# A change to a kernel

A Trainium2 kernel in raw Bass. Each change is traced through the code before it is run; then its result is given, and at the end why.

## The inputs

From the reference program:

~~~python
kernel_name = 'mk_decoder_preln_d1_seqx_r4_d9ed11'
~~~

The reference program's inputs, by name, type and shape:

~~~text
x: float32 [64, 128, 256]
ctx_1024: float32 [64, 128, 256]
L0_attn_qkv_w: float32 [256, 768]
L0_attn_qkv_b: float32 [768]
L0_attn_rq_w: float32 [256, 64]
L0_attn_rq_b: float32 [64]
L0_attn_rkv_w: float32 [256, 128]
L0_attn_rkv_b: float32 [128]
L0_attn_rout_w: float32 [64, 256]
L0_attn_rout_b: float32 [256]
L0_attn_out_w: float32 [256, 256]
L0_attn_out_b: float32 [256]
L0_attn_gl_w: float32 [16, 1]
L0_attn_gr_w: float32 [16, 1]
L0_xattn_Wq: float32 [256, 256]
L0_xattn_bq: float32 [256]
L0_xattn_Wk: float32 [256, 256]
L0_xattn_bk: float32 [256]
L0_xattn_Wv: float32 [256, 256]
L0_xattn_bv: float32 [256]
L0_xattn_gamma: float32 [256]
L0_xattn_beta: float32 [256]
L0_ffn_slot_init: float32 [64, 256]
L0_ffn_slot_scale: float32 [64, 1]
L0_ffn_w1: float32 [128, 512]
L0_ffn_b1: float32 [128]
L0_ffn_w2: float32 [64, 128]
L0_ffn_b2: float32 [64]
L0_ffn_gru_wih: float32 [768, 256]
L0_ffn_gru_whh: float32 [768, 256]
L0_ffn_gru_bih: float32 [768]
L0_ffn_gru_bhh: float32 [768]
L0_ffn_wv: float32 [256, 256]
L0_ffn_bv: float32 [256]
L0_ffn_wo: float32 [256, 256]
L0_ffn_bo: float32 [256]
L0_ffn_tau: float32 [1]
~~~

## The kernel

This version passes the check below. Parts that the changes do not touch are left out, as marked.

~~~python
from contextlib import ExitStack
import concourse.bass as bass
from concourse import mybir
F32 = mybir.dt.float32
BF16 = mybir.dt.bfloat16
ALU = mybir.AluOpType
ACT = mybir.ActivationFunctionType
AX = mybir.AxisListType
B, S, D = 64, 128, 256
C = D // 128
H, HD = 16, 16
LH, LAT = 4, S // 2
# ... lines 13 to 16 left out
PT = 2 * S
# ... lines 18 to 21 left out
SLOTS, TOPK = 64, 8
# ... lines 23 to 28 left out
class At:
    def __init__(self, i, off, by=2):
        self.i, self.off, self.by = i, off, by
    @property
    def row(self):
# ... lines 34 to 37 left out
    def back(self, k=1):
        return At(self.i, self.off - k, self.by)
# ... lines 40 to 45 left out
    def count(self, per, k):
        return self.i * (self.by * per) + (self.off * per + k)
    def turn(self, per, k):
        return self.i * (self.by // 2 * per) + (self.off // 2 * per + k)
def wait(eng, sem, value):
    if isinstance(value, int) and value <= 0:
        return
    eng.wait_ge(sem, value)
# ... lines 54 to 61 left out
def decoder(nc, a, out):
    with ExitStack() as ctx:
        def sem(name):
            return ctx.enter_context(nc.semaphore(name))
        def sb(name, shape, dt=F32):
            return ctx.enter_context(nc.sbuf_tensor(name, shape, dt))
        score_banks = ctx.enter_context(nc.psum_tensor("score_banks", [128, 4, 512], F32))
        bank = [score_banks[:, b, :] for b in range(4)]
        bank += [ctx.enter_context(nc.psum_tensor(f"bank{b}", [128, 512], F32)) for b in range(4, 8)]
        x_sb = sb("x_sb", [128, B, D])
        ident = sb("ident", [128, 128])
        ident_bf = sb("ident_bf", [128, 128], BF16)
        with ExitStack() as kept:
            cross = CrossWeights(nc, kept)
            with ExitStack() as scope:
                attentions(nc, scope, sem, a, bank, x_sb, ident, ident_bf, cross)
            slot_weights = SlotWeights(nc, kept, sem, a)
# ... lines 79 to 85 stand in the diff
            return scope.enter_context(nc.sbuf_tensor(name, shape, dt))
        G = 3 * D
        self.w1 = sb("w1", [128, 2 * C, 128])
        self.b1 = sb("b1", [128, 1])
        self.w2 = sb("w2", [128, SLOTS])
        self.b2 = sb("b2", [128, SLOTS])
# ... lines 92 to 99 left out
        self.b_o = sb("b_o", [128, D])
        self.slot_init = sb("slot_init", [128, D])
        self.slot_scale = sb("slot_scale", [128, 1])
        self.loaded = sem("f_weights_loaded")
# ... lines 104 to 109 left out
    def load(self, sp):
# ... lines 111 to 114 left out
        for k in range(2):
            half = slice(SLOTS * k, SLOTS * k + SLOTS)
            for tile, src in self.slot:
                sp.dma_start(tile[half, :], src).then_inc(self.loaded, 16)
class CrossWeights:
    def __init__(self, nc, scope):
        def sb(name, shape, dt=F32):
            return scope.enter_context(nc.sbuf_tensor(name, shape, dt))
# ... lines 123 to 135 left out
def attentions(nc, scope, sem, a, bank, x_sb, ident, ident_bf, cross):
    def sb(name, shape, dt=F32):
        return scope.enter_context(nc.sbuf_tensor(name, shape, dt))
# ... lines 139 to 163 left out
    xn = sb("xn", [128, 2, D])
# ... lines 165 to 204 left out
    x_bias = sb("x_bias", [128, 2, D])
# ... lines 206 to 208 left out
    pool_turn, sp_turn = sem("pool_turn"), sem("sp_turn")
    loaded, gate_loaded, cross_loaded = sem("weights_loaded"), sem("gate_weights_loaded"), sem("cross_weights_loaded")
    cross_made = sem("cross_consts_made")
    made, made_v = sem("consts_made_pool"), sem("consts_made_dve")
    def by_head(x):
        return x.rearrange("p (h n) -> p h n", n=HD + 1)
    with nc.Block() as block:
# ... lines 216 to 232 left out
        def _(sp):
            sp.dma_start(x_sb[:, 0:4, :], a["x"].rearrange("s p d -> p s d")[:, 0:4, :]).then_inc(loaded, 16)
# ... lines 235 to 248 left out
        def _(dve):
# ... lines 250 to 263 left out
            for w, g, products in terms:
                n = w.shape[1]
                nc.vector.tensor_tensor(products.rearrange("p c (h n) -> p c h n", n=HD), w[:, :, :, 0:HD],
                                        g[:].unsqueeze(1).unsqueeze(1).to_broadcast([128, n, H, HD]),
                                        ALU.mult).then_inc(made_v, 1)
            nc.vector.tensor_tensor(tmp[1][:, 1, :].rearrange("p (h n) -> p h n", n=HD),
                                    w_rout[:, 0:D].rearrange("p (h n) -> p h n", n=HD),
                                    gate_r[:].unsqueeze(1).to_broadcast([128, H, HD]), ALU.mult).then_inc(made_v, 1)
# ... lines 272 to 289 left out
            nc.vector.tensor_tensor(cross.b_k[:], cross.b_qk[:, 2:4].unsqueeze(1).to_broadcast([128, 2, 2]),
                                    cross.row_half[:].unsqueeze(2).to_broadcast([128, 2, 2]),
                                    ALU.mult).then_inc(cross_made, 1)
# ... lines 293 to 296 left out
        def _(pool):
# ... lines 298 to 315 left out
            nc.gpsimd.tensor_copy(ident_bf[:], ident[:]).then_inc(made, 1)
# ... lines 317 to 319 left out
    attn_phase(nc, sem, locals(), local=True)
def attn_phase(nc, sem, t, local):
    ph = 0 if local else 1
    P = "ab"[ph]
    a, bank, x_sb, ident, ident_bf = t["a"], t["bank"], t["x_sb"], t["ident"], t["ident_bf"]
    var_eps, minus_half, eps, pool_turn, sp_turn = (
# ... lines 326 to 328 left out
    (ctx_in, stats, moments, rstd, xn, xn_t, ctx_t, qk_f, qk_rest, qk_part, lat_f, lat_raw, lat_rest, lat_part) = (
        t[k] for k in ("ctx_in", "stats", "moments", "rstd", "xn", "xn_t", "ctx_t", "qk_f", "qk_rest", "qk_part",
                       "lat_f", "lat_raw", "lat_rest", "lat_part"))
# ... lines 332 to 337 left out
    (tmp, z_local, z_remote, gate_z, gate_t, gate, mix_t, x_bias, q_tok, lat_rows) = (
        t[k] for k in ("tmp", "z_local", "z_remote", "gate_z", "gate_t", "gate", "mix_t", "x_bias", "q_tok", "lat_rows"))
# ... lines 340 to 342 left out
    tr_bank, proj_bank, score_bank, av_bank, back_bank, out_bank = (
# ... lines 344 to 349 left out
    def s(name):
        return None if name in (only_context if local else only_local) else sem(f"{P}_{name}")
# ... lines 352 to 377 left out
    out_filled, xb_ready, x_done = s("out_filled"), s("xb_ready"), s("x_done")
# ... lines 379 to 386 left out
    with nc.Block() as block:
        @block.sync
        def _(sp):
            def load(at):
# ... lines 391 to 396 left out
                sp.dma_start(dst, source[:, bass.ds(at.row, 2), :]).then_inc(x_loaded[at.par], 16)
# ... lines 398 to 400 left out
            def step(at):
                p = at.par
                wait(sp, av_filled, at.count(GROUPS, -GROUPS))
                if at.off >= 2:
                    sp.sem_inc(sp_turn, 1)
# ... lines 406 to 409 left out
                for what, part in order:
                    if what != "lat" and part == 0:
                        wait(sp, q_ready if what == "q" else k_ready, at.count(1, 1))
# ... lines 413 to 444 left out
        def _(pe):
# ... lines 446 to 487 left out
            def project_lat(at):
                pe.wait_ge(q_ready, at.count(1, 1))
                project(proj_bank[0][:, 0:PT], lambda c: w_lat[:, c, :], xn_t).then_inc(lat_filled, 1)
# ... lines 491 to 599 left out
            def back(at, tt):
                pe.wait_ge(av_ready, at.count(2, tt + 1))
                if tt == 1:
                    pe.wait_ge(attn_ready, at.count(2, 1))
                elif local:
                    wait(pe, mixT_ready, at.count(1, 0))
                else:
                    qT = 2 if at.off + 1 < NPAIR or not isinstance(at.i, int) else 1
                    pe.wait_ge(qT_ready, at.count(1, qT))
                for g in range(4):
                    mm = pe.transpose(back_bank[:, 128 * g:128 * g + 128], av_t[tt][:, g, :], ident[:])
                mm.then_inc(back_filled, 1)
# ... lines 612 to 620 left out
            def project_out(at):
# ... lines 622 to 627 left out
                mm.then_inc(out_filled, 1)
# ... lines 629 to 669 left out
        def _(act):
            def copy_xn(at):
                act.wait_ge(xnT_filled, at.count(1, 1))
                wait(act, v_filled if local else q_filled, at.count(2 if local else 1, 0))
                nc.scalar.activation(xn_t[:].rearrange("p c t -> p (c t)"), tr_bank[:],
                                     ACT.Copy).then_inc(xnT_ready, 1)
            def copy_ctx(at):
                act.wait_ge(ctxT_filled, at.count(1, 1))
                wait(act, v_filled, at.count(2, 0))
                nc.scalar.activation(ctx_t.rearrange("p c t -> p (c t)"), out_bank[:],
                                     ACT.Copy).then_inc(ctxT_ready, 1)
            def step(at):
                prev, old, following = at.back(), at.back(2), at.back(-1)
                def copy_lat_t(tt):
                    act.wait_ge(lpT_filled, prev.count(2, tt + 1))
                    wait(act, lo_filled, prev.count(1, 0))
                    nc.scalar.activation(lat_pt[tt][:].rearrange("p h t -> p (h t)"), (tr_bank, out_bank)[tt][:],
                                         ACT.Copy).then_inc(lpT_ready, 1)
# ... lines 688 to 743 left out
                def exp(g):
# ... lines 745 to 1007 left out
        def _(pool):
# ... lines 1009 to 1017 left out
            def mask_weights(at, g):
                pool.wait_ge(exp_done, at.count(GROUPS, g + 1))
                pool.sem_inc(pool_turn, 1)
# ... lines 1021 to 1025 left out
            def bias_x(at):
                wait(pool, x_done, at.count(1, 0))
                nc.gpsimd.tensor_tensor(x_bias[:], x_pair(at), b_out[:].unsqueeze(1).to_broadcast([128, 2, D]),
                                        ALU.add).then_inc(xb_ready, 1)
# ... lines 1030 to 1034 left out
            def mix(at):
                pool.wait_ge(mix_step, at.count(2, 1))
                pool.wait_ge(gate_ready, at.count(1, 1))
                nc.gpsimd.tensor_tensor(heads(tmp[0]), heads(tmp[2]),
                                        gate[:].rearrange("p t h -> p (t h)").unsqueeze(2)
                                        .to_broadcast([128, 2 * H, HD]), ALU.mult).then_inc(mix_step, 1)
# ... lines 1041 to 1050 left out
            def scale_normed(at):
                pool.wait_ge(norm_ready, at.count(1, 1))
                nc.gpsimd.tensor_tensor(tmp[2][:], tmp[1][:], gamma[:].unsqueeze(1).to_broadcast([128, 2, D]),
                                        ALU.mult).then_inc(mix_step, 1)
# ... lines 1055 to 1059 left out
            def lat_weights(at):
                pool.wait_ge(lsum_step, at.count(3, 3))
                wait(pool, lpT_filled, at.count(2, 0))
                nc.gpsimd.tensor_tensor(
# ... lines 1064 to 1066 left out
                    .to_broadcast([128, 2 * LH, LAT, 2]), ALU.mult).then_inc(lp_ready, 1)
# ... lines 1068 to 1095 left out
def cross_attention(nc, scope, sem, a, score_banks, bank, x_sb, ident, ident_bf, cross, slot_weights):
    def sb(name, shape, dt=F32):
        return scope.enter_context(nc.sbuf_tensor("c_" + name, shape, dt))
    def s(name):
        return sem("c_" + name)
# ... lines 1101 to 1109 left out
    xn = sb("xn", [128, 2, D])
# ... lines 1111 to 1145 left out
    shift_step, x_done, pool_turn = s("shift_step"), s("x_done"), s("pool_turn")
# ... lines 1147 to 1150 left out
    with nc.Block() as block:
        @block.sync
        def _(sp):
            def load(at):
                wait(sp, ctxT_filled, at.count(1, -1))
                wait(sp, ctx_loaded[at.par], at.turn(16, 0))
                sp.dma_start(ctx_in[at.par][:], source[:, bass.ds(at.row, 2), :]).then_inc(ctx_loaded[at.par], 16)
# ... lines 1158 to 1164 left out
            sp.wait_ge(slot_weights.loaded, slot_weights.all_loaded)
# ... lines 1166 to 1268 left out
            def back(at, tt):
                pe.wait_ge(av_ready, at.count(2, tt + 1))
                if tt == 0:
                    pe.wait_ge(qT_ready, at.count(1, 2 if more(at) else 1))
                else:
                    pe.wait_ge(attn_ready, at.count(2, 1))
                for g in range(4):
                    mm = pe.transpose(back_bank[:, 128 * g:128 * g + 128], av_t[tt][:, g, :], ident[:])
                mm.then_inc(back_filled, 1)
# ... lines 1278 to 1313 left out
        def _(act):
            def copy_xn(at):
                act.wait_ge(xnT_filled, at.count(1, 1))
                wait(act, q_filled, at.count(1, 0))
                nc.scalar.activation(xn_t[:].rearrange("p c t -> p (c t)"), xT_bank[:],
                                     ACT.Copy).then_inc(xnT_ready, 1)
            def copy_ctx(at):
                act.wait_ge(ctxT_filled, at.count(1, 1))
                wait(act, v_filled, at.count(1, 0))
                nc.scalar.activation(ctx_t[:].rearrange("p c t -> p (c t)"), ctxT_bank[:],
                                     ACT.Copy).then_inc(ctxT_ready, 1)
            def evac_k(at):
                act.wait_ge(k_filled, at.count(1, 1))
                wait(act, sct_filled, at.count(2, -2))
                for half in range(2):
                    for e in range(2):
                        ins = nc.scalar.activation(k_z[at.par][half][:, e, :], k_bank[:, e * PT:e * PT + PT], ACT.Relu,
                                                   bias=cross.b_k[:, half, e:e + 1],
                                                   scale=cross.row_half[:, half:half + 1])
# ... lines 1333 to 1353 left out
            def copy_max(at, tt):
                act.wait_ge(maxT_filled, at.count(2, tt + 1))
                wait(act, sct_filled, at.count(2, tt - 1))
                nc.scalar.activation(max_t[:, tt, :], maxT_bank[:].bitcast(BF16)[:, 0:128],
                                     ACT.Copy).then_inc(maxT_ready, 1)
            def exp(at, tt):
                act.wait_ge(sct_filled, at.count(2, tt + 1))
                wait(act, av_filled, at.count(2, tt - 1))
                for g in range(4):
                    nc.scalar.activation(probs_t[tt][:, 4 * g:4 * g + 4, :].rearrange("p j q -> p (j q)"),
                                         score_banks[:, g, :], ACT.Exp, scale=SCALE).then_inc(exp_done, 1)
            def evac_av(at, tt):
                act.wait_ge(av_filled, at.count(2, tt + 1))
                wait(act, back_filled, at.count(2, tt - 1))
                nc.scalar.activation(av_t[tt][:].rearrange("p g t -> p (g t)"), av_bank[:],
                                     ACT.Copy).then_inc(av_ready, 1)
# ... lines 1370 to 1396 left out
        def _(dve):
# ... lines 1398 to 1431 left out
            def bias_v(at):
                dve.wait_ge(v_filled, at.count(1, 1))
                wait(dve, v_relu, at.count(1, 0))
                nc.vector.tensor_tensor(v_raw[:], v_bank[:].rearrange("p (t d) -> p t d", t=2),
                                        cross.b_v[:].unsqueeze(1).to_broadcast([128, 2, D]), ALU.add).then_inc(v_ready, 1)
            def normalise(at, tt):
# ... lines 1438 to 1441 left out
                nc.vector.reciprocal(inv[:, tt, :], sums[:, tt, :]).then_inc(sum_step, 1)
                dve.wait_ge(sum_step, at.count(4, 2 * tt + 2))
                wait(dve, sum_ready, at.count(1, 0))
                nc.vector.tensor_tensor(attn[:, tt, :].rearrange("p (h n) -> p h n", n=HD), src[:, :, 0:HD],
                                        inv[:, tt, :].unsqueeze(2).to_broadcast([128, H, HD]),
                                        ALU.mult).then_inc(attn_ready, 1)
# ... lines 1448 to 1501 left out
        def _(pool):
# ... lines 1503 to 1513 left out
            def mask_weights(at, tt):
                for g in range(4):
                    pool.wait_ge(exp_done, at.count(8, 4 * tt + g + 1))
                    pool.sem_inc(pool_turn, 1)
# ... lines 1518 to 1525 left out
            def scale_normed(at):
                pool.wait_ge(norm_ready, at.count(1, 1))
                nc.gpsimd.tensor_tensor(scaled[:], normed[:], cross.gamma[:].unsqueeze(1).to_broadcast([128, 2, D]),
                                        ALU.mult).then_inc(shift_step, 1)
# ... lines 1530 to 1545 left out
                    out_deviation(old)
                if second.real:
                    x_deviation(second)
# ... lines 1549 to 1555 stand in the diff
    PS = 2 * SLOTS
    NOT_CHOSEN = -3e38
    tau_abs = sb("tau_abs", [128, 1])
    inv_tau = sb("inv_tau", [128, 1])
    bv_cols = sb("bv_cols", [128, C, 128])
    slot0 = sb("slot0", [128, D])
    slot0_t = sb("slot0_t", [128, C, PS])
    mean_w = sb("mean_w", [SLOTS, 1])
    slot_mean = sb("slot_mean", [128, C])
    b1_all = sb("b1_all", [128, 1])
    h_gates = sb("h_gates", [128, G])
    rz_const = sb("rz_const", [128, 2 * D])
# ... lines 1568 to 1574 stand in the diff
    rstd = sb("f_rstd", [128, 2])
    minus_half = sb("f_minus_half", [128, 2])
    eps = sb("f_eps", [128, 2])
    XW = D + 1
    xn_all = sb("f_xn", [128, 4, 2, XW])
    xn = [xn_all[:, i, :, :] for i in range(4)]
    xn_t = sb("f_xn_t", [128, C, PT])
    h_t = sb("h_t", [128, PT])
    logits = sb("logits", [128, 2, SLOTS])
    top = sb("top", [128, 2, TOPK])
    rest = sb("rest", [128, 2, SLOTS])
    neg_top = sb("neg_top", [128, 2])
    expd = sb("expd", [128, 2, SLOTS])
# ... lines 1588 to 1596 stand in the diff
    gi_t = sb("gi_t", [128, C, PS])
    rz = sb("rz", [128, 2 * D])
    rz_t = sb("rz_t", [128, 2 * D])
# ... lines 1600 to 1602 left out
    n_out = sb("n_out", [128, D])
    h_n = sb("h_n", [128, D])
    z_hn = sb("z_hn", [128, D])
# ... lines 1606 to 1612 stand in the diff
        @block.vector
        def _(dve):
# ... lines 1615 to 1631 stand in the diff
            dve.wait_ge(prep_p, 2)
            nc.vector.tensor_copy(slot_mean[:], bank[1][:, 0:C]).then_inc(prep_v, 1)
            dve.wait_ge(prep_p, 3)
            nc.vector.tensor_tensor(b1_all[:], bank[2][:, 0:1], w.b1[:], ALU.add).then_inc(prep_v, 1)
# ... lines 1636 to 1653 stand in the diff
            for c in range(C):
# ... lines 1655 to 1661 stand in the diff
            for lo, hi, b in ((0, 512, 3), (512, G, 4)):
                for c in range(C):
                    mm = pe.matmul(bank[b][:, 0:hi - lo], slot0_t[:, c, :], w.w_hh[:, c, lo:hi], start=(c == 0), stop=(c == C - 1))
            mm.then_inc(prep_p, 1)
            for d in range(C):
                for c in range(C):
                    pe.matmul(bank[5][:, D * d:D * d + D], w.wv[:, c, 128 * d:128 * d + 128], w.wo[:, c, :],
                              start=(c == 0), stop=(c == C - 1), skip_group_check=True)
# ... lines 1670 to 1698 stand in the diff
            pairs(sp, step, LAST, by=BY)
            for k in range(2):
                sp.wait_ge(stored[k], 16 * (NPAIR // 2))
        @block.tensor
        def _(pe):
# ... lines 1704 to 1712 stand in the diff
                pe.wait_ge(hid_ready, at.count(1, 1))
                wait(pe, logit_ready, at.count(1, 0))
                for tt in range(2):
                    mm = pe.matmul(logit_bank[:, SLOTS * tt:SLOTS * tt + SLOTS], h_t[:, S * tt:S * tt + S], w.w2[:],
                                   start=True, stop=True, skip_group_check=True)
                mm.then_inc(logit_filled, 1)
            def transpose_x(at):
                pe.wait_ge(xn_ready, at.count(1, 1))
                wait(pe, xnT_ready, at.count(1, 0))
                for tt in range(2):
                    for c in range(C):
                        mm = pe.transpose(tr_bank[:, c * PT + tt * S:c * PT + tt * S + S],
                                          xn[at.off % BY][:, tt, 128 * c:128 * c + 128], ident[:])
                mm.then_inc(xnT_filled, 1)
# ... lines 1727 to 1732 stand in the diff
            def transpose_slots(at):
                pe.wait_ge(slot_ready, at.count(1, 1))
                wait(pe, val_ready, at.count(1, 0))
                for c in range(C):
                    mm = pe.transpose(new_bank[:, PS * c:PS * c + PS], slot_new[:, 128 * c:128 * c + 128], ident[:])
                mm.then_inc(newT_filled, 1)
            def slot_values(at):
                pe.wait_ge(newT_ready, at.count(1, 1))
# ... lines 1741 to 1756 stand in the diff
                for lo, hi, b in ((0, 2 * D, 0), (2 * D, G, 1)):
                    for c in range(C):
                        mm = pe.matmul(gate_bank[b][:, 0:hi - lo], gi_t[:, c, :], w.w_ih[:, c, lo:hi],
                                       start=(c == 0), stop=(c == C - 1))
# ... lines 1761 to 1776 stand in the diff
        @block.scalar
        def _(act):
            def copy_xn(at):
                act.wait_ge(xnT_filled, at.count(1, 1))
                wait(act, hid_filled, at.count(1, 0))
                nc.scalar.activation(xn_t[:].rearrange("p c t -> p (c t)"), tr_bank[:], ACT.Copy).then_inc(xnT_ready, 1)
            def copy_slots(at):
                act.wait_ge(newT_filled, at.count(1, 1))
                wait(act, val_filled, at.count(1, 0))
                nc.scalar.activation(slot_new_t[:].rearrange("p c n -> p (c n)"), new_bank[:, 0:C * PS],
                                     ACT.Copy).then_inc(newT_ready, 1)
            def gelu(at):
                act.wait_ge(hid_filled, at.count(1, 1))
# ... lines 1790 to 1799 stand in the diff
                nc.scalar.activation(gi_t[:].rearrange("p c n -> p (c n)"), in_bank[:, 0:C * PS],
                                     ACT.Copy).then_inc(giT_ready, 1)
            def exp(at):
                act.wait_ge(negtop_ready, at.count(1, 1))
                wait(act, alpha_ready, at.count(2, 0))
                for tt in range(2):
                    ins = nc.scalar.activation(expd[:, tt, :], logits[:, tt, :], ACT.Exp, bias=neg_top[:, tt:tt + 1])
                ins.then_inc(exp_ready, 1)
            def gates(at):
                act.wait_ge(rz_ready, at.count(1, 1))
                wait(act, slot_ready, at.count(1, 0))
                nc.scalar.activation(rz_t[:], rz[:], ACT.Tanh, scale=0.5).then_inc(rz_tanh, 1)
            def candidate(at):
                act.wait_ge(n_in_ready, at.count(1, 1))
# ... lines 1814 to 1821 stand in the diff
        @block.vector
        def _(dve):
            def x_rows(at, tt):
                return x_sb[:, bass.ds(at.row + tt, 1), :].rearrange("p s d -> p (s d)")
# ... lines 1826 to 1833 left out
            def norm_scale(at):
                dve.wait_ge(ln_scaled, at.count(1, 1))
                wait(dve, in_filled, at.count(1, 1 - BY))
                for tt in range(2):
                    ins = nc.vector.tensor_scalar(xn[at.off % BY][:, tt, 0:D], x_rows(at, tt), moments[:, tt, 0:1],
                                                  rstd[:, tt:tt + 1], ALU.subtract, ALU.mult)
                ins.then_inc(xn_ready, 1)
# ... lines 1841 to 1859 stand in the diff
                for tt in range(2):
                    ins = nc.vector.max(top[:, tt, :], logits[:, tt, :])
# ... lines 1862 to 1868 stand in the diff
            def route_weights(at):
                dve.wait_ge(pick_step, at.count(4, 1))
                dve.wait_ge(exp_ready, at.count(1, 1))
                for tt in range(2):
                    ins = nc.vector.scalar_tensor_tensor(chosen[:, tt, :], rest[:, tt, :], NOT_CHOSEN, expd[:, tt, :],
                                                         ALU.is_le, ALU.mult)
                ins.then_inc(pick_step, 1)
                dve.wait_ge(pick_step, at.count(4, 2))
                nc.vector.tensor_reduce(chosen_sum[:], chosen[:], AX.X, ALU.add).then_inc(pick_step, 1)
# ... lines 1878 to 1886 stand in the diff
                wait(dve, rz_tanh, at.count(1, 0))
# ... lines 1888 to 1897 stand in the diff
                nc.vector.tensor_tensor(n_in[:], gate_bank[1][:, 0:D], r_hn_c[:], ALU.add).then_inc(n_in_ready, 1)
            def new_slots(at):
                dve.wait_ge(hn_ready, at.count(1, 1))
                nc.vector.scalar_tensor_tensor(z_hn[:], rz_t[:, D:2 * D], 1.0, h_n[:], ALU.add,
                                               ALU.mult).then_inc(zhn_ready, 1)
                dve.wait_ge(zhn_ready, at.count(1, 1))
                wait(dve, newT_filled, at.count(1, 0))
                nc.vector.scalar_tensor_tensor(slot_new[:], z_hn[:], 0.5, n_out[:], ALU.mult,
                                               ALU.add).then_inc(slot_ready, 1)
# ... lines 1907 to 1944 stand in the diff
            norm_scale(At(0, 0))
            dve.wait_ge(ln_step, 2)
            norm_stats(At(0, 1))
            pairs(dve, step, LAST, ahead=1, by=BY)
        @block.gpsimd
        def _(pool):
# ... lines 1951 to 1955 left out
            def reset_gate(at):
                pool.wait_ge(rz_tanh, at.count(1, 1))
                nc.gpsimd.tensor_tensor(r_hn[:], rz_t[:, 0:D], half_hn[:], ALU.mult).then_inc(rhn_step, 1)
                pool.wait_ge(rhn_step, at.count(1, 1))
                wait(pool, n_in_ready, at.count(1, 0))
                nc.gpsimd.tensor_tensor(r_hn_c[:], r_hn[:], n_const[:], ALU.add).then_inc(rhn_ready, 1)
            def old_less_candidate(at):
# ... lines 1963 to 1981 stand in the diff
    import numpy as np
    import concourse.bacc as bacc
    from concourse import mybir as mb
    from concourse.bass_utils import run_bass_kernel_spmd
    given = {k: np.asarray(v) for k, v in inputs.items()}
    def attn(name):
        return given["L0_attn_" + name]
    def xattn(name):
        return given["L0_xattn_" + name]
    def ffn(name):
        return given["L0_ffn_" + name]
# ... lines 1993 to 2036 left out
~~~

## The check

Each version is built for the chip and then run in the instruction-level simulator with its race detector on. The run must end, and the outputs must be finite and agree with the reference within bounds. A version can fail by a data race, a semaphore race, a deadlock, NaN or inf, wrong values, a read of memory that it has not written, or a refusal by the build. The simulator fills memory that was never written with NaN and refuses most reads of bytes that still belong to an earlier tile. The race detector takes semaphore waits and drains, with what follows from them, as order. Queue order serves between TensorE's matmuls and transposes, except in the row-tile case below; on another engine it does not order a compute instruction's write after an earlier compute instruction's read, whatever the distance. It also counts as data races, when nothing orders them, two engines on one PSUM bank and 32-partition quadrant, reads included; two matmuls from different row tiles of one tiling mode into one bank and quadrant; and two Pool instructions in which different Q7 cores both read or both write the same 16 partitions, the cores being counted from each operand's start partition. A wait on an engine's compute instruction covers its earlier compute instructions. Most reads of SBUF or PSUM bytes last written under another tensor's name are refused, padding included.

## Change 1, to the kernel above

~~~diff
--- before.py
+++ after.py
@@ -79,7 +79,7 @@
             with ExitStack() as scope:
                 cross_attention(nc, scope, sem, a, score_banks, bank, x_sb, ident, ident_bf, cross, slot_weights)
             with ExitStack() as scope:
-                slots(nc, scope, sem, a, out, bank, x_sb, ident, slot_weights)
+                slots(nc, scope, sem, a, out, score_banks, bank, x_sb, ident, slot_weights)
 class SlotWeights:
     def __init__(self, nc, scope, sem, a):
         def sb(name, shape, dt=F32):
@@ -1549,7 +1549,7 @@
             x_deviation(At(0, 0))
             x_deviation(At(0, 1))
             pairs(pool, step, TAIL, ahead=1)
-def slots(nc, scope, sem, a, out, bank, x_sb, ident, w):
+def slots(nc, scope, sem, a, out, score_banks, bank, x_sb, ident, w):
     def sb(name, shape, dt=F32):
         return scope.enter_context(nc.sbuf_tensor(name, shape, dt))
     G = 3 * D
@@ -1568,7 +1568,7 @@
     half_hn = sb("half_hn", [128, D])
     n_const = sb("n_const", [128, D])
     w_vo = sb("w_vo", [128, C, D])
-    b_vo = sb("b_vo", [128, D])
+    b_all = sb("b_all", [128, D])
     stats = sb("f_stats", [128, 2, 6])
     moments = sb("f_moments", [128, 2, 2])
     var_eps = sb("f_var_eps", [128, 2])
@@ -1588,9 +1588,8 @@
     chosen = sb("chosen", [128, 2, SLOTS])
     chosen_sum = sb("chosen_sum", [128, 2])
     chosen_inv = sb("chosen_inv", [128, 2])
-    alpha_all = sb("alpha", [128, 2, 2, PS])
-    alpha = [alpha_all[:, i, :, :] for i in range(2)]
-    alpha_t = [sb(f"alpha_t{i}", [128, 2, 128]) for i in range(4)]
+    alpha = [sb(f"alpha{i}", [128, 2, SLOTS]) for i in range(2)]
+    alpha_t = [sb(f"alpha_t{i}", [128, 128]) for i in range(4)]
     w_sum = sb("w_sum", [128, 1])
     w_inv = sb("w_inv", [128, 1])
     gi = sb("gi", [128, D])
@@ -1606,7 +1605,6 @@
     slot_new = sb("slot_new", [128, D])
     slot_new_t = sb("slot_new_t", [128, C, PS])
     slot_val = sb("slot_val", [128, D])
-    x_bias = sb("f_x_bias", [128, 2, D])
     y = [sb(f"y{i}", [128, 2, D]) for i in range(2)]
     prep_v, prep_p = sem("f_prep_dve"), sem("f_prep_pe")
     with nc.Block() as block:
@@ -1615,17 +1613,16 @@
             nc.vector.memset(minus_half[:], -0.5)
             nc.vector.memset(eps[:], LN_EPS)
             nc.vector.memset(mean_w[:], 1.0 / SLOTS).then_inc(prep_v, 1)
-            nc.vector.memset(alpha_all[:], 0.0).then_inc(prep_v, 1)
             nc.vector.memset(xn_all[:, :, :, D:XW], 1.0).then_inc(prep_v, 1)
             dve.wait_ge(w.loaded, w.all_loaded)
             nc.vector.tensor_scalar(slot0[:], w.slot_init[:], w.slot_scale[:, 0:1], None, ALU.mult).then_inc(prep_v, 1)
             nc.vector.tensor_copy(bv_cols[:], w.bv[:].unsqueeze(2).to_broadcast([128, C, 128])).then_inc(prep_v, 1)
             nc.vector.scalar_tensor_tensor(tau_abs[:], w.tau[:], -1.0, w.tau[:], ALU.mult, ALU.max).then_inc(prep_v, 1)
+            dve.wait_ge(prep_v, 5)
+            nc.vector.tensor_scalar(tau_abs[:], tau_abs[:], 0.1, None, ALU.add).then_inc(prep_v, 1)
             dve.wait_ge(prep_v, 6)
-            nc.vector.tensor_scalar(tau_abs[:], tau_abs[:], 0.1, None, ALU.add).then_inc(prep_v, 1)
+            nc.vector.reciprocal(inv_tau[:], tau_abs[:]).then_inc(prep_v, 1)
             dve.wait_ge(prep_v, 7)
-            nc.vector.reciprocal(inv_tau[:], tau_abs[:]).then_inc(prep_v, 1)
-            dve.wait_ge(prep_v, 8)
             nc.vector.tensor_scalar(w.b2[:], w.b2[:], inv_tau[:, 0:1], None, ALU.mult).then_inc(prep_v, 1)
             dve.wait_ge(prep_p, 1)
             nc.vector.tensor_copy(slot0_t[:].rearrange("p c n -> p (c n)"), bank[0][:, 0:C * PS]).then_inc(prep_v, 1)
@@ -1636,18 +1633,18 @@
             dve.wait_ge(prep_p, 4)
             nc.vector.tensor_tensor(h_gates[:, 0:512], bank[3][:], w.b_hh[:, 0:512], ALU.add).then_inc(prep_v, 1)
             nc.vector.tensor_tensor(h_gates[:, 512:G], bank[4][:, 0:G - 512], w.b_hh[:, 512:G], ALU.add).then_inc(prep_v, 1)
-            dve.wait_ge(prep_v, 14)
+            dve.wait_ge(prep_v, 13)
             nc.vector.tensor_tensor(rz_const[:], h_gates[:, 0:2 * D], w.b_ih[:, 0:2 * D], ALU.add).then_inc(prep_v, 1)
             nc.vector.tensor_scalar(half_hn[:], h_gates[:, 2 * D:G], 0.5, None, ALU.mult).then_inc(prep_v, 1)
-            dve.wait_ge(prep_v, 16)
+            dve.wait_ge(prep_v, 15)
             nc.vector.tensor_tensor(n_const[:], half_hn[:], w.b_ih[:, 2 * D:G], ALU.add).then_inc(prep_v, 1)
             dve.wait_ge(prep_p, 5)
             nc.vector.tensor_copy(w_vo[:].rearrange("p c n -> p (c n)"), bank[5][:, 0:C * D]).then_inc(prep_v, 1)
-            nc.vector.tensor_copy(b_vo[:], bank[6][:, 0:D]).then_inc(prep_v, 1)
-            dve.wait_ge(prep_v, 19)
+            nc.vector.tensor_tensor(b_all[:], bank[6][:, 0:D], w.b_o[:], ALU.add).then_inc(prep_v, 1)
+            dve.wait_ge(prep_v, 18)
         @block.tensor
         def _(pe):
-            pe.wait_ge(prep_v, 4)
+            pe.wait_ge(prep_v, 3)
             for c in range(C):
                 mm = pe.transpose(bank[0][:, PS * c:PS * c + PS], slot0[:, 128 * c:128 * c + 128], ident[:])
             mm.then_inc(prep_p, 1)
@@ -1655,7 +1652,7 @@
                 mm = pe.matmul(bank[1][:, c:c + 1], slot0[0:SLOTS, 128 * c:128 * c + 128], mean_w[:],
                                start=True, stop=True, skip_group_check=True)
             mm.then_inc(prep_p, 1)
-            pe.wait_ge(prep_v, 11)
+            pe.wait_ge(prep_v, 10)
             for c in range(C):
                 mm = pe.matmul(bank[2][:, 0:1], w.w1[:, C + c, :], slot_mean[:, c:c + 1], start=(c == 0), stop=(c == C - 1))
             mm.then_inc(prep_p, 1)
@@ -1670,29 +1667,32 @@
             for c in range(C):
                 mm = pe.matmul(bank[6][:, 0:D], bv_cols[:, c, :], w.wo[:, c, :], start=(c == 0), stop=(c == C - 1))
             mm.then_inc(prep_p, 1)
-    tr_bank, hid_bank, logit_bank, in_bank, gate_bank, new_bank, out_bank = (
-        bank[0], bank[1], bank[2], bank[3], bank[4:6], bank[6], bank[7])
+    tr_bank, hid_bank, out_bank, gate_bank, new_bank, in_bank = (
+        bank[0], bank[1], bank[2:4], bank[4:6], bank[6], bank[7])
+    logit_bank = hid_bank[:, PT:PT + 2 * SLOTS]
     def s(name):
         return sem(f"f_{name}")
     ln_eps, ln_scaled = s("ln_eps"), s("ln_scaled")
     ln_step, xn_ready, xnT_filled, xnT_ready = s("ln_step"), s("xn_ready"), s("xnT_filled"), s("xnT_ready")
     hid_filled, hid_ready, logit_filled, logit_ready = s("hid_filled"), s("hid_ready"), s("logit_filled"), s("logit_ready")
     top_ready, negtop_ready, exp_ready = s("top_ready"), s("negtop_ready"), s("exp_ready")
-    pick_step, alpha_ready, alphaT_filled, alphaT_ready = s("pick_step"), s("alpha_ready"), s("alphaT_filled"), s("alphaT_ready")
+    pick_step, alpha_ready, alphaT_ready = s("pick_step"), s("alpha_ready"), s("alphaT_ready")
     in_filled, in_step, giT_filled, giT_ready = s("in_filled"), s("in_step"), s("giT_filled"), s("giT_ready")
     gate_filled, rz_ready, rz_tanh, rhn_step, rhn_ready = s("gate_filled"), s("rz_ready"), s("rz_tanh"), s("rhn_step"), s("rhn_ready")
+    gi_ready = s("gi_ready")
     n_in_ready, n_ready, hn_ready, zhn_ready, slot_ready = s("n_in_ready"), s("n_ready"), s("hn_ready"), s("zhn_ready"), s("slot_ready")
     newT_filled, newT_ready, val_filled, val_ready = s("newT_filled"), s("newT_ready"), s("val_filled"), s("val_ready")
-    out_filled, xb_ready, y_ready = s("out_filled"), s("xb_ready"), s("y_ready")
+    out_filled, y_ready, dve_turn = s("out_filled"), s("y_ready"), s("dve_turn")
+    pool_turn = s("pool_turn")
     stored = [s(f"stored{i}") for i in range(2)]
     dest = out.rearrange("s p d -> p s d")
     BY = 4
-    LAST = 4
+    LAST = 5
     with nc.Block() as block:
         @block.sync
         def _(sp):
             def step(at):
-                give = at.back(4)
+                give = at.back(5)
                 if give.real:
                     sp.wait_ge(y_ready, give.count(1, 1))
                     sp.dma_start(dest[:, bass.ds(give.row, 2), :], y[give.par][:]).then_inc(stored[give.par], 16)
@@ -1704,9 +1704,10 @@
             def slot_inputs(at):
                 pe.wait_ge(alpha_ready, at.count(2, 2))
                 wait(pe, giT_ready, at.count(1, 0))
+                wait(pe, alphaT_ready, at.count(1, 0))
                 for tt in range(2):
                     half = slice(SLOTS * tt, SLOTS * tt + SLOTS)
-                    mm = pe.matmul(in_bank[half, 0:XW], alpha[at.par][:, tt, half], xn[at.off % BY][:, tt, :],
+                    mm = pe.matmul(in_bank[half, 0:XW], alpha[at.par][:, tt, :], xn[at.off % BY][:, tt, :],
                                    start=True, stop=True, skip_group_check=True)
                 mm.then_inc(in_filled, 1)
             def route(at):
@@ -1727,6 +1728,7 @@
             def hidden(at):
                 pe.wait_ge(xnT_ready, at.count(1, 1))
                 wait(pe, hid_ready, at.count(1, 0))
+                wait(pe, logit_ready, at.count(1, 0))
                 for c in range(C):
                     mm = pe.matmul(hid_bank[:, 0:PT], w.w1[:, c, :], xn_t[:, c, :], start=(c == 0), stop=(c == C - 1))
                 mm.then_inc(hid_filled, 1)
@@ -1741,16 +1743,12 @@
                 for c in range(C):
                     mm = pe.matmul(new_bank[:, 0:D], slot_new_t[:, c, :], w_vo[:, c, :], start=(c == 0), stop=(c == C - 1))
                 mm.then_inc(val_filled, 1)
-            def transpose_alpha(at):
-                wait(pe, y_ready, at.count(1, -2))
-                for tt in range(2):
-                    mm = pe.transpose(out_bank[:, 128 * tt:128 * tt + 128], alpha[at.par][:, tt, :], ident[:])
-                mm.then_inc(alphaT_filled, 1)
             def transpose_inputs(at):
-                pe.wait_ge(in_step, at.count(3, 3))
+                pe.wait_ge(gi_ready, at.count(1, 1))
                 for c in range(C):
-                    mm = pe.transpose(in_bank[:, PS * c:PS * c + PS], gi[:, 128 * c:128 * c + 128], ident[:])
-                mm.then_inc(giT_filled, 1)
+                    pe.transpose(in_bank[:, PS * c:PS * c + PS], gi[:, 128 * c:128 * c + 128], ident[:])
+                pe.transpose(in_bank[:, 2 * PS:3 * PS], alpha[at.par][:].rearrange("p t n -> p (t n)"),
+                             ident[:]).then_inc(giT_filled, 1)
             def gates(at):
                 pe.wait_ge(giT_ready, at.count(1, 1))
                 wait(pe, n_in_ready, at.count(1, 0))
@@ -1761,16 +1759,16 @@
                 mm.then_inc(gate_filled, 1)
             def give_out(at):
                 pe.wait_ge(val_ready, at.count(1, 1))
-                later = 3 if at.back(-2).real else 2 if at.back(-1).real else 1
-                pe.wait_ge(alphaT_ready, at.count(1, later))
-                for tt in range(2):
-                    mm = pe.matmul(out_bank[:, D * tt:D * tt + D], alpha_t[at.off % BY][:, tt, :], slot_val[:],
+                pe.wait_ge(alphaT_ready, at.count(1, 1))
+                wait(pe, y_ready, at.count(1, 0))
+                for tt in range(2):
+                    half = slice(SLOTS * tt, SLOTS * tt + SLOTS)
+                    mm = pe.matmul(out_bank[tt][:, 0:D], alpha_t[at.off % BY][half, :], slot_val[half, :],
                                    start=True, stop=True, skip_group_check=True)
                 mm.then_inc(out_filled, 1)
             def step(at):
-                for back, what in ((2, slot_inputs), (1, route), (0, transpose_x), (4, transpose_slots),
-                                   (2, transpose_alpha), (2, transpose_inputs), (0, hidden), (4, slot_values),
-                                   (2, gates), (4, give_out)):
+                for back, what in ((1, route), (0, transpose_x), (5, give_out), (2, slot_inputs), (4, transpose_slots),
+                                   (0, hidden), (2, transpose_inputs), (4, slot_values), (2, gates)):
                     if at.back(back).real:
                         what(at.back(back))
             pairs(pe, step, LAST, by=BY)
@@ -1790,10 +1788,14 @@
                 wait(act, logit_filled, at.count(1, 0))
                 nc.scalar.activation(h_t[:], hid_bank[:, 0:PT], ACT.Gelu, bias=b1_all[:, 0:1]).then_inc(hid_ready, 1)
             def copy_alpha(at):
-                act.wait_ge(alphaT_filled, at.count(1, 1))
+                act.wait_ge(giT_filled, at.count(1, 1))
                 wait(act, out_filled, at.count(1, 1 - BY))
-                nc.scalar.activation(alpha_t[at.off % BY][:].rearrange("p t n -> p (t n)"), out_bank[:, 0:256],
+                nc.scalar.activation(alpha_t[at.off % BY][:], in_bank[:, 2 * PS:3 * PS],
                                      ACT.Copy).then_inc(alphaT_ready, 1)
+            def scale_inputs(at):
+                act.wait_ge(in_step, at.count(2, 2))
+                wait(act, giT_filled, at.count(1, 0))
+                nc.scalar.activation(gi[:], in_bank[:, 0:D], ACT.Copy, scale=w_inv[:, 0:1]).then_inc(gi_ready, 1)
             def copy_inputs(at):
                 act.wait_ge(giT_filled, at.count(1, 1))
                 wait(act, gate_filled, at.count(1, 0))
@@ -1814,8 +1816,8 @@
                 wait(act, slot_ready, at.count(1, 0))
                 nc.scalar.activation(n_out[:], n_in[:], ACT.Tanh).then_inc(n_ready, 1)
             def step(at):
-                for back, what in ((3, gates), (0, copy_xn), (4, copy_slots), (2, copy_alpha),
-                                   (2, copy_inputs), (3, candidate), (1, exp), (0, gelu)):
+                for back, what in ((3, gates), (0, copy_xn), (4, copy_slots), (2, scale_inputs), (3, candidate),
+                                   (2, copy_inputs), (2, copy_alpha), (1, exp), (0, gelu)):
                     if at.back(back).real:
                         what(at.back(back))
             pairs(act, step, LAST, by=BY)
@@ -1841,19 +1843,17 @@
             def mean_inputs(at):
                 dve.wait_ge(in_filled, at.count(1, 1))
                 nc.vector.tensor_scalar(w_sum[:], in_bank[:, D:XW], 1e-8, None, ALU.add).then_inc(in_step, 1)
-                dve.wait_ge(in_step, at.count(3, 1))
+                dve.wait_ge(in_step, at.count(2, 1))
+                wait(dve, gi_ready, at.count(1, 0))
                 nc.vector.reciprocal(w_inv[:], w_sum[:]).then_inc(in_step, 1)
-                dve.wait_ge(in_step, at.count(3, 2))
-                wait(dve, giT_filled, at.count(1, 0))
-                nc.vector.tensor_scalar(gi[:], in_bank[:, 0:D], w_inv[:, 0:1], None, ALU.mult).then_inc(in_step, 1)
             def slot_values(at):
                 dve.wait_ge(val_filled, at.count(1, 1))
                 wait(dve, out_filled, at.count(1, 0))
-                nc.vector.tensor_tensor(slot_val[:], new_bank[:, 0:D], b_vo[:], ALU.add).then_inc(val_ready, 1)
+                nc.vector.tensor_tensor(slot_val[:], new_bank[:, 0:D], b_all[:], ALU.add).then_inc(val_ready, 1)
             def route_logits(at):
                 dve.wait_ge(logit_filled, at.count(1, 1))
                 wait(dve, exp_ready, at.count(1, 0))
-                nc.vector.scalar_tensor_tensor(logits[:], logit_bank[:, 0:2 * SLOTS].rearrange("p (t n) -> p t n", t=2),
+                nc.vector.scalar_tensor_tensor(logits[:], logit_bank.rearrange("p (t n) -> p t n", t=2),
                                                inv_tau[:, 0:1], w.b2[:].unsqueeze(1).to_broadcast([128, 2, SLOTS]),
                                                ALU.mult, ALU.add).then_inc(logit_ready, 1)
             def route_top(at):
@@ -1862,7 +1862,7 @@
                 ins.then_inc(top_ready, 1)
             def route_mark(at):
                 dve.wait_ge(top_ready, at.count(1, 1))
-                nc.vector.tensor_scalar(neg_top[:], top[:, :, 0], -1.0, None, ALU.mult).then_inc(negtop_ready, 1)
+                dve.sem_inc(dve_turn, 1)
                 for tt in range(2):
                     ins = nc.vector.match_replace(rest[:, tt, :], top[:, tt, :], logits[:, tt, :], NOT_CHOSEN)
                 ins.then_inc(pick_step, 1)
@@ -1878,9 +1878,9 @@
                 dve.wait_ge(pick_step, at.count(4, 3))
                 nc.vector.reciprocal(chosen_inv[:], chosen_sum[:]).then_inc(pick_step, 1)
                 dve.wait_ge(pick_step, at.count(4, 4))
-                wait(dve, alphaT_filled, at.count(1, -1))
-                for tt in range(2):
-                    nc.vector.tensor_scalar(alpha[at.par][:, tt, SLOTS * tt:SLOTS * tt + SLOTS], chosen[:, tt, :],
+                wait(dve, giT_filled, at.count(1, -1))
+                for tt in range(2):
+                    nc.vector.tensor_scalar(alpha[at.par][:, tt, :], chosen[:, tt, :],
                                             chosen_inv[:, tt:tt + 1], None, ALU.mult).then_inc(alpha_ready, 1)
             def gates(at):
                 dve.wait_ge(gate_filled, at.count(1, 1))
@@ -1888,10 +1888,9 @@
                 nc.vector.tensor_tensor(rz[:], gate_bank[0][:], rz_const[:], ALU.add).then_inc(rz_ready, 1)
             def output(at):
                 dve.wait_ge(out_filled, at.count(1, 1))
-                dve.wait_ge(xb_ready, at.count(1, 1))
                 wait(dve, stored[at.par], at.turn(16, 0))
-                nc.vector.tensor_tensor(y[at.par][:], out_bank[:].rearrange("p (t d) -> p t d", t=2), x_bias[:],
-                                        ALU.add).then_inc(y_ready, 1)
+                nc.vector.tensor_tensor(y[at.par][:], score_banks[:, 2:4, 0:D],
+                                        x_sb[:, bass.ds(at.row, 2), :], ALU.add).then_inc(y_ready, 1)
             def candidate(at):
                 dve.wait_ge(rhn_ready, at.count(1, 1))
                 wait(dve, n_ready, at.count(1, 0))
@@ -1907,38 +1906,39 @@
             def step(at):
                 following, second = at.back(-1), at.back(-2)
                 norms = at.real and following.real
-                routed, fed, updated, given = (at.back(k) for k in (1, 2, 3, 4))
+                routed, fed, updated, renewed, given = (at.back(k) for k in (1, 2, 3, 4, 5))
                 if norms:
                     dve.wait_ge(ln_step, following.count(2, 1))
                     dve.wait_ge(xn_ready, at.count(1, 1))
-                if fed.real:
-                    mean_inputs(fed)
+                if updated.real:
+                    gates(updated)
                 if routed.real:
                     route_logits(routed)
                 if norms:
                     norm_moments()
+                if routed.real:
+                    dve.wait_ge(logit_ready, routed.count(1, 1))
+                    dve.sem_inc(dve_turn, 1)
+                    route_top(routed)
+                if fed.real:
+                    mean_inputs(fed)
+                if routed.real:
+                    route_mark(routed)
+                if given.real:
+                    output(given)
                 if updated.real:
                     candidate(updated)
-                if routed.real:
-                    dve.wait_ge(logit_ready, routed.count(1, 1))
                 if at.real and second.real:
                     dve.wait_ge(ln_step, following.count(2, 2))
                     norm_stats(second)
-                if routed.real:
-                    route_top(routed)
-                    route_mark(routed)
-                if given.real:
-                    slot_values(given)
                 if norms:
                     norm_scale(following)
                 if updated.real:
                     new_slots(updated)
+                if renewed.real:
+                    slot_values(renewed)
                 if routed.real:
                     route_weights(routed)
-                if fed.real:
-                    gates(fed)
-                if given.real:
-                    output(given)
             norm_stats(At(0, 0))
             dve.wait_ge(ln_step, 1)
             norm_moments()
@@ -1963,19 +1963,20 @@
                 pool.wait_ge(n_ready, at.count(1, 1))
                 wait(pool, zhn_ready, at.count(1, 0))
                 nc.gpsimd.tensor_tensor(h_n[:], slot0[:], n_out[:], ALU.subtract).then_inc(hn_ready, 1)
-            def bias_x(at):
-                wait(pool, y_ready, at.count(1, 0))
-                nc.gpsimd.tensor_tensor(x_bias[:], x_sb[:, bass.ds(at.row, 2), :],
-                                        w.b_o[:].unsqueeze(1).to_broadcast([128, 2, D]), ALU.add).then_inc(xb_ready, 1)
+            def negate_top(at):
+                pool.wait_ge(top_ready, at.count(1, 1))
+                wait(pool, exp_ready, at.count(1, 0))
+                pool.sem_inc(pool_turn, 1)
+                nc.gpsimd.tensor_scalar(neg_top[:], top[:, :, 0], -1.0, None, ALU.mult).then_inc(negtop_ready, 1)
             def step(at):
                 if at.back(3).real:
                     reset_gate(at.back(3))
+                if at.back(1).real:
+                    negate_top(at.back(1))
                 if at.real and not at.last:
                     one_over_deviation(At(at.i, at.off + 1, at.by))
                 if at.back(3).real:
                     old_less_candidate(at.back(3))
-                if at.back(4).real:
-                    bias_x(at.back(4))
             one_over_deviation(At(0, 0))
             pairs(pool, step, LAST, ahead=1, by=BY)
 def kernel(**inputs):
~~~

### Trace

1. Hunks in order.
- `score_banks` is passed to `slots`.
- `b_vo` becomes `b_all`.
- `alpha` shrinks to two `[128, 2, SLOTS]` tiles, `alpha_t` to four `[128, 128]`. The `alpha_all` memset and `x_bias` go.
- The `prep_v` waits are renumbered, and `w.b_o` is added into `b_all`.
- Banks: logits join bank 1 at columns 256:384, `out_bank` is banks 2 and 3, `in_bank` is bank 7.
- Semaphores: `gi_ready`, `dve_turn`, `pool_turn` are added; `alphaT_filled` and `xb_ready` go. `LAST` is 5, output moves to `back(5)`.
- PE, ACT, DVE and Pool step orders change. `gi` moves to ACT, `neg_top` to Pool, and the alpha transpose shares `giT_filled`.

2. Prep counts. Increments on DVE: `mean_w` 1, ones column 2, `slot0` 3, `bv_cols` 4, `tau_abs` 5. `wait_ge(prep_v, 5)` precedes the add (6), the wait for 6 precedes the reciprocal (7), the wait for 7 precedes `w.b2` (8). Then come `slot0_t` 9, `slot_mean` 10, `b1_all` 11, `h_gates` 12 and 13, `rz_const` 14, `half_hn` 15, `n_const` 16, `w_vo` 17, `b_all` 18. The waits 13, 15 and 18 match. PE's 3 covers `slot0`, and its 10 covers `slot_mean`, `slot0_t` and `bv_cols`. All counts moved by exactly one.

3. Does the folded bias keep the value? `chosen` is multiplied by `chosen_inv`, the reciprocal of its sum, so each token's weights over its 64 slots sum to 1. Adding `w.b_o` to every row of `slot_val` therefore adds it once to each token. `w.b_o` is in the weights that `w.loaded` covers, by the old `[128, D]` use in `bias_x`. `y` now adds only `x_sb`. The values agree.

4. Layout of alpha. Old tiles held zeros in the other sequence's 64 slots. Now the transpose of `alpha[at.par]` as `p (t n)` puts sequence tt's slots on partitions 64·tt to 64·tt+63. `give_out` takes `alpha_t[half, :]` and `slot_val[half, :]`, K=64, M=128. `slot_inputs` takes K=128, M=64 and writes partitions 0:64 and 64:128, as before, now of bank 7. Both `tt` slices of `alpha` are written before use, so the missing memset leaves no unwritten bytes.

5. Do the K=64 matmuls collide? They start at partitions 0 and 64, so they are different row tiles, and the Trainium skill's page on PSUM says different row tiles may not write one bank at once. The destinations are `out_bank[tt][:, 0:D]`, banks 2 and 3. Only tt=0 ever writes bank 2 and only tt=1 bank 3 in this block. No pair shares a bank.

6. `output` reads `score_banks[:, 2:4, 0:D]`: shape `[128, 2, 256]`, one PSUM input and one SBUF input on DVE, which is legal. `bank[2]` and `bank[3]` are slices of that same tensor. `give_out` waits `y_ready` count(1,0), DVE waits `out_filled`; both banks are handed over cleanly.

7. Bank 1 has PE, ACT and DVE. For pair n: `hidden(n)` waits `hid_ready` and `logit_ready` for n-1, so both earlier readers are done. `gelu(n)` waits `hid_filled(n)`. `route(n)` waits `hid_ready(n)`, so gelu has read. `route_logits(n)` waits `logit_filled(n)`. Could `gelu(n)` meet DVE reading n-1? No: `wait(pe, logit_ready, at.count(1, 0))` in `hidden` stands between. Columns 256:384 fit in 512, and clearing written-bits on the hidden columns is harmless after their group has ended.

8. Bank 7, pair n. `slot_inputs` writes 0:257. DVE reads column 256 and does its first `in_step`; the reciprocal is the second. ACT `scale_inputs` waits 2n+2, reads 0:256, and raises `gi_ready`. PE's transposes write 0:256 and 256:384 after `gi_ready(n)`, hence after column 256 was read. ACT copies both after `giT_filled`. `slot_inputs(n+1)` waits both `giT_ready` and `alphaT_ready`. Every handover is semaphored.

9. Small buffers. `w_sum` rewritten at n+1 is behind `in_filled(n+1)`, which leads back through `giT_ready(n)`, `gi_ready(n)` to the reciprocal. `w_inv` waits `gi_ready`. `gi` waits `giT_filled`, and the increment on the last transpose covers the earlier two. `alpha[par]` at n waits `giT_filled` at n-1, so pair n-2 has been transposed and, earlier on PE, used by `slot_inputs`.

10. Rings of four. `copy_alpha(n)` waits `out_filled` at n-3, which means `give_out(n-4)` is done, the previous user of that slot. `norm_scale(m+1)` waits `in_filled` at m-2, covering pair m-3, the previous user of its `xn` slot.

11. `neg_top` on Pool. It reads SBUF `top`, legal. It waits `top_ready(n)` and `exp_ready` for n-1. Can `route_top(n)` overwrite `top` while Pool still reads n-1? `route_logits(n)` waits `exp_ready(n-1)`, and ACT `exp(n-1)` had waited `negtop_ready(n-1)`. `match_replace` reads are covered by the `pick_step` wait in `route_weights`. ACT's view of `logits` comes through `negtop_ready`, `top_ready` and DVE's own wait on `logit_ready`. `dve_turn` and `pool_turn` have no printed wait in this block.

12. Deadlock, a middle step m=10. PE: route(9), transpose_x(10), give_out(5), slot_inputs(8), transpose_slots(6), hidden(10), transpose_inputs(8), slot_values(6), gates(8). DVE: gates(7), whose `gate_filled` came at step 9; logits(9), top(9), mean_inputs(8), mark(9), output(5), candidate(7), new_slots(7), slot_values(6), weights(9). `give_out(5)` needs `val_ready(5)` and `y_ready(4)` from DVE step 9 and `alphaT_ready(5)` from ACT step 7.

13. ACT at step 10: gates(7) needs DVE's first act; copy_slots(6) needs `slot_ready(6)` from step 9 through PE; scale_inputs(8) needs mean_inputs(8); candidate(7) needs Pool `reset_gate(7)` and DVE; copy_inputs(8) and copy_alpha(8) need PE's transpose; exp(9) needs Pool `negate_top(9)`; gelu(10) needs hidden(10). Pool's reset_gate(7), negate_top(9), deviation(11) and old_less_candidate(7) need what DVE issues in the order gates, logits, moments, top, candidate. PE gates(8) waits `n_in_ready(7)`, from DVE candidate(7), which needs only PE work ahead of it. DVE's late slot_values(6) needs PE slot_values(6), issued after transpose_inputs(8). No cycle.

14. First and last trips. At step 5 `output(0)` first runs: `y_ready` becomes 1, and SP's `give` is also `back(5)`. `stored` at pair 5 waits 2·16, from pairs 1 and 3. At the tail, pair 31 leaves at step 36, which is five past 31, and `LAST` is 5. Whether `pairs` peels enough leading steps for five when `BY` is 4 lies in left-out lines; `LAST` is its argument, and nothing printed shows a limit at 4.

15. Forecast. No fault found in the printed lines. The riskiest new access is the alpha transpose over column 256 of bank 7, closed by `pe.wait_ge(gi_ready, at.count(1, 1))` together with `wait(pe, alphaT_ready, at.count(1, 0))`. The residual doubt is the unseen peeling in `pairs`. A pass is expected.

Verdict before the run: it passes the check (chance of passing: 83 in 100).

### Result

The version passed the check. It also gave the right result on a Trainium2 chip.

## Why change 1 passed

A near version deadlocked:

~~~text
DeadlockException: Deadlock detected!
simulate(): machine quiescent with 13 timeline(s) still parked — deadlock:
  The program has branches, so an instruction said to be still to come may never run.
  Core 0: PE is stuck at I-8036 (Matmult, kernel.py:1766): f_y_ready (Sem248) is 0 and must be >= 1. Nothing found on this core adds to it.
  Core 0: SP is stuck at I-7807 (DMACopy, kernel.py:1698): f_y_ready (Sem248) is 0 and must be >= 1. Nothing found on this core adds to it.
[cut]
~~~

From that version to this one:

~~~diff
--- before.py
+++ after.py
@@ -1688,10 +1688,10 @@
     dest = out.rearrange("s p d -> p s d")
     BY = 4
-    LAST = 4
+    LAST = 5
     with nc.Block() as block:
         @block.sync
         def _(sp):
             def step(at):
-                give = at.back(4)
+                give = at.back(5)
                 if give.real:
                     sp.wait_ge(y_ready, give.count(1, 1))
@@ -1768,6 +1768,6 @@
                 mm.then_inc(out_filled, 1)
             def step(at):
-                for back, what in ((1, route), (0, transpose_x), (2, slot_inputs), (4, transpose_slots), (0, hidden),
-                                   (2, transpose_inputs), (4, slot_values), (2, gates), (4, give_out)):
+                for back, what in ((1, route), (0, transpose_x), (5, give_out), (2, slot_inputs), (4, transpose_slots),
+                                   (0, hidden), (2, transpose_inputs), (4, slot_values), (2, gates)):
                     if at.back(back).real:
                         what(at.back(back))
@@ -1907,5 +1907,5 @@
                 following, second = at.back(-1), at.back(-2)
                 norms = at.real and following.real
-                routed, fed, updated, given = (at.back(k) for k in (1, 2, 3, 4))
+                routed, fed, updated, renewed, given = (at.back(k) for k in (1, 2, 3, 4, 5))
                 if norms:
                     dve.wait_ge(ln_step, following.count(2, 1))
@@ -1925,4 +1925,6 @@
                 if routed.real:
                     route_mark(routed)
+                if given.real:
+                    output(given)
                 if updated.real:
                     candidate(updated)
@@ -1934,6 +1936,6 @@
                 if updated.real:
                     new_slots(updated)
-                if given.real:
-                    slot_values(given)
+                if renewed.real:
+                    slot_values(renewed)
                 if routed.real:
                     route_weights(routed)
~~~

`y_ready` has one printed increment, at the end of `output`. Two engines wait on it: SP before each store, with `sp.wait_ge(y_ready, give.count(1, 1))`, and PE in `give_out`, with `wait(pe, y_ready, at.count(1, 0))`. The line that keeps both alive is the call in DVE's `step`, `if given.real:` / `output(given)`.

The diff from the near version adds that call; it also moves SP's store and PE's `give_out` from four back to five. Without it `output` was defined but never called, so the message says of `f_y_ready` that it is 0 and "Nothing found on this core adds to it". SP, I-7807, stands at the store of pair 0, which needs 1. PE, I-8036, stands in `give_out`: pair 0 asks for 0, which `wait` skips, so pair 1 is likely the one that needs 1. The rule comes from code and message: a wait with no increment never ends.

In the passing version `given` is five back on DVE, as `give` is on SP and `give_out` on PE. At step 10 PE issues `give_out` for pair 5, needing five increments; DVE gave the fifth for pair 4 at step 9. DVE then runs `output` for pair 5 after `route_mark`, and every PE result it needs by then is issued no later than `give_out`, except `slot_inputs` for pair 8, which waits on nothing from that `output`.

The trace in hindsight. Steps 12 and 14 decided it: they place `output(5)` in DVE's order, match `give_out(5)` with `y_ready(4)` from step 9, and put `output` and SP's store both five back. One phrase is false as worded, without effect. Step 13 says of candidate(7), "which needs only PE work ahead of it"; it also waits `rhn_ready` from Pool, which follows `rz_tanh` from ACT. Both come earlier in the step, so no cycle forms. Step 14 rested on left-out lines for the peeling in `pairs`; the result settles that five back works with `BY` of 4. The trace ranked the alpha transpose over bank 7 as riskiest, while the near run broke for want of the `output` call, which step 12 lists without noting it as the sole source of `y_ready`.

To carry over. When a rewrite reorders the stages of a software pipeline, check that every function holding a semaphore's only increment is still called in its engine's `step`, and at a distance back that its waiters' counts allow.
